# A change to a kernel

A Trainium2 kernel in raw Bass. Each change is traced through the code before it is run; then its result is given, and at the end why.

## The inputs

From the reference program:

~~~python
kernel_name = 'mk_perceiver_d1_seqx_r4_5efe26'
~~~

The reference program's inputs, by name, type and shape:

~~~text
x: float32 [1, 256, 512]
ctx_2048: float32 [1, 4096, 512]
mask_BxS2_bk0: bool [1, 4096]
L0_attn_w_qkv: float32 [512, 1536]
L0_attn_w_out: float32 [512, 512]
L0_attn_q_gain: float32 [16]
L0_ffn_gate_w: float32 [512, 64]
L0_ffn_gate_proj_w: float32 [64, 512, 192]
L0_ffn_up_proj_w: float32 [64, 512, 192]
L0_ffn_down_proj_w: float32 [64, 192, 512]
~~~

## The kernel

This version passes the check below. Parts that the changes do not touch are left out, as marked.

~~~python
import numpy as np
import concourse.bass as bass
from concourse import mybir
# ... lines 4 to 9 stand in the diff
ACT = mybir.ActivationFunctionType
AX = mybir.AxisListType
P = 128
TOK, D = 256, 512
TH = TOK // P
DC = D // P
# ... lines 16 to 21 left out
EXP_N, TOPK, INTER = 64, 8, 192
TEAM = 4
TEAMS = EXP_N // TEAM
BLK = P // TEAM
RING = 4
LAPS = TEAMS // RING
EARLY = 3
FIXED = EARLY * TEAM
LATE = TEAMS - EARLY
# ... lines 31 to 34 left out
XSCALE = float(1.0 / np.sqrt(np.float32(D)))
BIG = 1e30
LOWEST = -3.0e38
def perceiver(nc, x, ctxm, mask, w_qkv, w_out, q_gain, gate_w, gate_proj, up_proj, down_proj,
              rope_cs, out):
    es = ExitStack()
    with es:
        def sb(name, shape, dt=F32):
            return es.enter_context(nc.sbuf_tensor(name, shape, dt))
        def sem(name):
            return es.enter_context(nc.semaphore(name))
        psum = es.enter_context(nc.psum_tensor("psum", [P, 8, 512], F32))
        bank = [psum[:, i, :] for i in range(8)]
# ... lines 48 to 58 stand in the diff
        col_i = sb("col_i", [P, 1])
        row8 = sb("row8", [NG, NG])
        x_sb = sb("x_sb", [P, TH, D])
        xn = sb("xn", [P, TH, D])
        xnT = sb("xnT", [P, DC, TOK])
# ... lines 64 to 73 left out
        col_b = sb("col_b", [EXP_N, 1], BF16)
        pick = sb("pick", [NG, NG])
        pick_b = sb("pick_b", [NG, NG], BF16)
        after = sb("after", [NG, 1])
        before = sb("before", [NG, 1])
        plan = sb("plan", [1, 16], I32)
        any_valid = sb("any_valid", [P, 1])
        GU_W = DC * INTER
        DOWN_AT = 2 * GU_W
        TAIL_AT = DOWN_AT + D
        SLOT_W = TAIL_AT + D // 2
        TEAM_W = TEAM * SLOT_W
        store = sb("store", [P, RING * TEAM_W + 7168])
        def carver(at, end):
            pos = [at]
            def carve(shape, dt=F32):
                n = int(np.prod(shape[1:])) * (4 if dt == F32 else 2) // 4
                assert pos[0] + n <= end, (pos, n, end)
                a = store[:, pos[0]:pos[0] + n]
                pos[0] += n
                if dt != F32:
                    a = a.bitcast(dt)
                names = "abcd"[:len(shape) - 1]
                if len(names) > 1:
                    a = a.rearrange(f"p ({' '.join(names)}) -> p {' '.join(names)}",
                                    **{k: v for k, v in zip(names[:-1], shape[1:])})
                return a
            return carve
        ring = [store[:, r * TEAM_W:(r + 1) * TEAM_W].rearrange("p (e n) -> p e n", e=TEAM) for r in range(RING)]
        LAST = EARLY * TEAM_W
        END = RING * TEAM_W + 7168
        carve = carver(LAST - TEAM_W, LAST)
        probs = carve([P, TH, 2, GRP])
        probsT = carve([P, TH, 2, KC, P])
        o_acc = carve([P, TH, D])
        carve = carver(LAST, END)
        wqkv_sb = carve([P, DC, 3 * D])
        wout_sb = carve([P, DC, D])
        ctx = carve([P, 2, KC, D])
        ctxT = carve([P, 2, DC, GRP])
        carve = carver(LAST + DC * 4 * D, END)
        squares = carve([P, TH, 2 * D])
        rot = carve([P, 4, 256])
        qk_n = carve([P, TH, 2 * D])
        v_sb = carve([P, TH, D])
        qkT = carve([P, HG, 2 * TOK])
        carve = carver(LAST, LAST + DC * 3 * D)
        s_probs = carve([P, 2, 4, 3 * P])
        s_probsT = carve([P, 3, 4, P])
# ... lines 123 to 149 stand in the diff
        m_grp = sb("m_grp", [P, 2, TH])
        m_diff = sb("m_diff", [P, TH])
        nbias = sb("nbias", [P, TH])
        alpha = sb("alpha", [P, TH])
        r_sum = sb("r_sum", [P, TH, 2])
        r_pair = sb("r_pair", [P, TH])
        l_run = sb("l_run", [P, TH])
# ... lines 157 to 162 stand in the diff
        head_ss = sb("head_ss", [P, TH, 2 * HEADS])
        head_r = sb("head_r", [P, TH, 2 * HEADS])
        head_t = sb("head_t", [P, TH, 2 * HEADS])
        s_max = sb("s_max", [P, 2, TH * 4])
        s_nmax = sb("s_nmax", [P, 2, TH * 4])
        logits = sb("logits", [P, TH, EXP_N])
        top8 = sb("top8", [P, TH, 8])
        cut = sb("cut", [P, TH, EXP_N])
        ntop = sb("ntop", [P, TH])
        rsum = sb("rsum", [P, TH])
        turns = sb("turns", [1, EXP_N], I32)
        cnt_i = sb("cnt_i", [1, TEAMS], I32)
        rounds = sb("rounds", [1, TEAMS], I32)
# ... lines 176 to 187 left out
        s_xnt = sem("normedT_in_psum")
# ... lines 189 to 191 left out
        s_t = sem("ctxT_in_psum")
        s_ta = sem("ctxT_copied_act")
        s_td = sem("ctxT_copied_dve")
# ... lines 195 to 207 left out
        s_tables = sem("tables_ready")
# ... lines 209 to 228 left out
        s_x2 = sem("x2_ready")
        s_lg = sem("logits_in_psum")
        s_tv = sem("top_values_ready")
        s_ex = sem("router_exp_ready")
# ... lines 233 to 238 stand in the diff
        s_xp = sem("third_parts_ready")
        s_trn = sem("turn_table_ready")
        s_lst = sem("turn_lists_in_psum")
        s_cnt = sem("turns_and_rounds_ready")
# ... lines 243 to 249 stand in the diff
        s_xg = sem("gathered_in_psum")
        s_xgc = sem("gathered_ready")
        s_w = [sem(f"weights_loaded_{r}") for r in range(RING)]
        s_gu = sem("gate_up_in_psum")
        s_si = sem("silu_ready")
        s_h = sem("hidden_ready")
# ... lines 256 to 262 stand in the diff
        y_half = (psum[:, 6, D // 2:], psum[:, 7, 0:D // 2])
        y_whole = psum[:, 6:8, :].rearrange("p b n -> p (b n)")[:, D // 2:D // 2 + D]
        QK_BANKS = (6, 7, 0, 1)
        PT_BANKS = (6, 7, 0)
        class Chain:
            def __init__(self, eng, s, base=0):
                self.eng, self.s, self.base, self.n = eng, s, base, 0
            def step(self, ins, wait=True):
                self.n += 1
                ins.then_inc(self.s, 1)
                if wait:
                    self.wait()
            def wait(self):
                self.eng.wait_ge(self.s, self.base + self.n)
        ctx_rows = ctxm[0].rearrange("(g c p) d -> g p c d", g=NG, p=P)
        @block.sync
        def _(sp):
            sp.dma_start(mask_u8[:, :], mask[0].rearrange("(g n) -> g n", g=NG)).then_inc(s_mask, 16)
            sp.dma_start(x_sb[:, :, :], x[0].rearrange("(h p) d -> p h d", p=P)).then_inc(s_x, 16)
            sp.dma_start(wqkv_sb, w_qkv.rearrange("(p c) n -> p c n", c=DC)).then_inc(s_wq, 16)
            sp.wait_ge(s_plan, 1)
            n = sp.value_load(plan[0:1, 15:16], min_val=1, max_val=NG // 2)
            with sp.Fori(0, n) as i:
                pair = [sp.value_load(plan[0:1, bass.ds(i * 2 + j, 1)], min_val=0, max_val=NG - 1) for j in range(2)]
                sp.wait_ge(s_o, 2 * i + 2)
                for j, g in enumerate(pair):
                    sp.dma_start(ctx[:, j], ctx_rows[g]).then_inc(s_ctx[j], 16)
            sp.dma_start(wout_sb, w_out.rearrange("(c p) n -> p c n", c=DC)).then_inc(s_wo, 16)
            sp.dma_start(gate_sb[:, :, :], gate_w.rearrange("(p c) n -> p c n", c=DC)).then_inc(s_gw, 16)
            def team_of(q):
                return [sp.value_load(turns[0:1, bass.ds(q * TEAM + j, 1)], min_val=0, max_val=EXP_N - 1) for j in range(TEAM)]
            def load_team(team, r):
                for j, e in enumerate(team):
                    lane = ring[r][:, j]
                    for dst, src in ((lane[:, 0:GU_W], gate_proj[bass.ds(e, 1)].rearrange("e (p c) n -> p (e c n)", c=DC)),
# ... lines 298 to 301 left out
                        sp.dma_start(dst, src).then_inc(s_w[r], 16)
# ... lines 303 to 307 left out
            sp.wait_ge(s_cnt, 2)
            load_team(team_of(EARLY), EARLY)
            done = sp.alloc_register("sp_done")
            sp.reg_mov(done, 0)
            def reload(q, r):
                count = sp.value_load(rounds[0:1, bass.ds(q - RING, 1)], min_val=1, max_val=TOK // BLK)
                sp.reg_add(done, done, count)
                team = team_of(q)
                sp.wait_ge(s_y, sp.snap(done))
                load_team(team, r)
            with sp.Fori(1, LAPS) as lap:
# ... lines 319 to 325 left out
        def _(pool):
            ch = Chain(pool, s_gpc)
            ch.step(pool.memset(ident[:, :], 0.0), wait=False)
            ch.step(pool.memset(ones_b[:, :], 1.0), wait=False)
            ch.step(pool.memset(ident_b[:, :], 0.0), wait=False)
            ch.step(pool.memset(causal_b[:, :, :], 0.0), wait=False)
            ch.step(pool.memset(later_b[:, :, :], 1.0), wait=True)
            pool.affine_select(out=ident[:, :], in_=ident[:, :], compare_op=ALU.not_equal, fill=1.0,
                               base=0, pattern=[[-1, P]], channel_multiplier=1).then_inc(s_const, 1)
            pool.affine_select(out=later_b[:, :, :], in_=later_b[:, :, :], compare_op=ALU.is_gt, fill=0.0,
                               base=0, pattern=[[-P, TH], [1, TOK]], channel_multiplier=-1).then_inc(s_const, 1)
            pool.iota(col_i[:, :], pattern=[[0, 1]], base=0, channel_multiplier=1,
                      allow_small_or_imprecise_dtypes=True).then_inc(s_const, 1)
            pool.iota(row8[:, :], pattern=[[1, NG]], base=0, channel_multiplier=0,
                      allow_small_or_imprecise_dtypes=True).then_inc(s_const, 1)
            pool.affine_select(out=ident_b[:, :], in_=ident_b[:, :], compare_op=ALU.not_equal, fill=1.0,
                               base=0, pattern=[[-1, P]], channel_multiplier=1).then_inc(s_tables, 1)
# ... lines 343 to 349 stand in the diff
                      allow_small_or_imprecise_dtypes=True).then_inc(s_tables, 1)
            ch.step(pool.iota(order_col[:, :], pattern=[[0, 1]], base=0, channel_multiplier=-1,
                              allow_small_or_imprecise_dtypes=True))
            pool.iota(order_col[0:FIXED, :], pattern=[[0, 1]], base=FIXED * AHEAD, channel_multiplier=-AHEAD,
                      allow_small_or_imprecise_dtypes=True).then_inc(s_tables, 1)
            pool.iota(turn_row[:, 0:FIXED], pattern=[[1, FIXED]], base=0, channel_multiplier=0,
                      allow_small_or_imprecise_dtypes=True).then_inc(s_tables, 1)
            pairs = turn_row[:, FIXED:EXP_N - TEAM].rearrange("p (m k j) -> p m k j", k=2, j=TEAM)
            for k, (base, stride) in enumerate(((FIXED, TEAM), (EXP_N - TEAM, -TEAM))):
                pool.iota(pairs[:, :, k], pattern=[[stride, LATE // 2], [1, TEAM]], base=base, channel_multiplier=0,
# ... lines 360 to 396 stand in the diff
            yi, vi = y.bitcast(I32), v.bitcast(I32)
            ch.step(dve.tensor_scalar(yi, vi, 1, None, ALU.logical_shift_right))
            ch.step(dve.tensor_scalar(yi, yi, -1.0, float(0x5F3759DF), ALU.mult, ALU.add))
            for _ in range(3):
                ch.step(dve.tensor_tensor(t, y, y, ALU.mult))
                ch.step(dve.scalar_tensor_tensor(t, t, -0.5, v, ALU.mult, ALU.mult))
                ch.step(dve.scalar_tensor_tensor(y, t, 1.5, y, ALU.add, ALU.mult))
        def half_norm(dve, ch, h):
# ... lines 405 to 407 left out
            ch.step(dve.tensor_scalar(v, meanvar[:, h, 1:2], EPS_LN, float(1 << 26), ALU.add, ALU.mult))
            zi = z.bitcast(I32)
            ch.step(dve.tensor_scalar(zi, v.bitcast(I32), 1, None, ALU.logical_shift_right))
            ch.step(dve.tensor_scalar(zi, zi, -1.0, float(0x5F3759DF - (1 << 31)), ALU.mult, ALU.add))
            for c in (3.0, 12.0, 768.0):
                ch.step(dve.tensor_scalar(u, z, z, v, ALU.mult, ALU.mult))
                ch.step(dve.tensor_scalar(z, u, c, z, ALU.subtract, ALU.mult))
            dve.tensor_scalar(xn[:, h, :], x_sb[:, h, :], meanvar[:, h, 0:1], z,
                              ALU.subtract, ALU.mult).then_inc(s_xn, 1)
        def transpose_half(pe, b, h):
            for c in range(DC):
                last = pe.transpose(bank[b][:, c * P:(c + 1) * P], xn[:, h, c::DC], ident[:, :])
            last.then_inc(s_xnt, 1)
        def half_of_xnT(h):
            return xnT[:, :, h * P:(h + 1) * P]
        def chunks(b):
            return bank[b].rearrange("p (c t) -> p c t", c=DC)
# ... lines 425 to 430 stand in the diff
            ch.step(dve.memset(alpha[:, :], 0.0), wait=False)
            ch.step(dve.memset(l_run[:, :], 0.0), wait=False)
            ch.step(dve.memset(m_run[:, :], LOWEST), wait=False)
            dve.wait_ge(s_const, 4)
            ch.step(dve.tensor_copy(col_b[:, :], col_i[0:EXP_N, :]), wait=False)
            dve.wait_ge(s_mask, 16)
            ch.step(dve.tensor_reduce(flag[:, :], mask_u8[:, :], AX.X, ALU.max))
            dve.tensor_copy(flag_b[:, :], flag[:, :]).then_inc(s_flag, 1)
            ch.step(dve.tensor_scalar(bias8[:, :], mask_u8[:, :], 1.0, BIG, ALU.subtract, ALU.mult))
            dve.wait_ge(s_pos, 1)
            ch.step(dve.tensor_scalar(after[:, :], col_i[0:NG, :], bank[2][0:NG, 1:2], bank[2][0:NG, 0:1], ALU.add, ALU.subtract))
            ch.step(dve.tensor_scalar(before[:, :], bank[2][0:NG, 0:1], after[:, :], flag[:, :], ALU.subtract, ALU.mult))
            ch.step(dve.tensor_scalar(pick[:, :], row8[:, :], after[:, :], before[:, :], ALU.subtract, ALU.is_equal))
            dve.tensor_copy(pick_b[:, :], pick[:, :]).then_inc(s_pick, 1)
            ch.step(dve.tensor_scalar(any_valid[:, :], bank[2][:, 1:2], 1.0, None, ALU.min), wait=False)
            ch.step(dve.memset(plan[:, :], 0))
            half_n = plan[0:1, 15:16]
            ch.step(dve.tensor_scalar(half_n, bank[2][0:1, 1:2], 1.0, None, ALU.add))
# ... lines 449 to 455 left out
            for h in range(TH):
                dve.wait_ge(s_xnt, h + 1)
# ... lines 458 to 461 left out
            with dve.Fori(0, n) as i:
                lc = Chain(dve, s_dvl, base=i * STEPS)
                for h in range(TH):
                    dve.wait_ge(s_o, 2 * i + h + 1)
                    dve.scalar_tensor_tensor(o_acc[:, h], o_acc[:, h], alpha[:, h:h + 1], bank[4 + 2 * h],
                                             ALU.mult, ALU.add).then_inc(s_oc, 1)
                for j in range(2):
                    dve.tensor_scalar(bias_g[:, j], bias8[:, :], pick[:, bass.ds(2 * i + j, 1)], None,
                                      ALU.mult).then_inc(s_bias, 1)
                def copy_ctxT(j):
                    for c in (1, 3):
                        dve.wait_ge(s_t, 2 * DC * i + DC * j + c + 1)
                        dve.tensor_copy(ctxT[:, j, c], bank[c]).then_inc(s_td, 1)
                def first_max(h):
# ... lines 476 to 478 left out
                    lc.step(dve.tensor_tensor(m_low[:, hs], m_run[:, hs], m_grp[:, 0, hs], ALU.max), wait=False)
                def second_max(h):
# ... lines 481 to 483 left out
                    dve.tensor_scalar(nbias[:, hs], m_grp[:, 1, hs], m_low[:, hs], -XSCALE, ALU.max, ALU.mult).then_inc(s_nb, 1)
                    lc.step(dve.tensor_tensor(m_new[:, hs], m_low[:, hs], m_grp[:, 1, hs], ALU.max))
                    dve.tensor_tensor(m_diff[:, hs], m_run[:, hs], m_new[:, hs], ALU.subtract).then_inc(s_md, 1)
# ... lines 487 to 498 left out
                lc.step(dve.tensor_copy(m_run[:, :], m_new[:, :]), wait=False)
                dve.wait_ge(s_al, 2 * i + 2)
                lc.step(dve.tensor_tensor(l_old[:, :], l_run[:, :], alpha[:, :], ALU.mult), wait=False)
# ... lines 502 to 507 left out
            for h in range(TH):
                ch.step(dve.scalar_tensor_tensor(x_sb[:, h], o_acc[:, h], a_scale[:, h:h + 1], x_sb[:, h],
                                                 ALU.mult, ALU.add), wait=False)
            ch.wait()
            for h in range(TH):
                dve.wait_ge(s_o, 2 * n + h + 1)
                dve.scalar_tensor_tensor(x_sb[:, h], bank[4 + 2 * h], o_scale[:, h:h + 1], x_sb[:, h],
                                         ALU.mult, ALU.add).then_inc(s_x1, 1)
                dve.wait_ge(s_x1, h + 1)
                half_norm(dve, ch, h)
            dve.wait_ge(s_xnt, TH + 2)
            dve.tensor_copy(half_of_xnT(1), chunks(7)).then_inc(s_xnd, 1)
            dve.wait_ge(s_small, 32)
            for h in range(TH):
# ... lines 522 to 526 left out
                for j in range(2):
                    ch.step(dve.tensor_tensor(
# ... lines 529 to 531 left out
                        ALU.mult), wait=False)
                ch.wait()
                even = qk_n[:, h].rearrange("p (a d) -> p a d", d=2 * HD)
                t1, t2 = even[:, :, 0:HD // 2], even[:, :, HD // 2:HD]
                cos = cs_sb[:, h, 0, :].unsqueeze(1).to_broadcast([P, HEADS, HD // 2])
                sin = cs_sb[:, h, 1, :].unsqueeze(1).to_broadcast([P, HEADS, HD // 2])
                parts = [rot[:, n].rearrange("p (a d) -> p a d", d=HD // 2) for n in range(4)]
                for dst, t, f in zip(parts, (t1, t2, t1, t2), (cos, sin, sin, cos)):
                    ch.step(dve.tensor_tensor(dst, t, f, ALU.mult), wait=False)
                ch.wait()
                ch.step(dve.tensor_tensor(t1, parts[0], parts[1], ALU.subtract), wait=False)
                dve.tensor_tensor(t2, parts[2], parts[3], ALU.add).then_inc(s_rot, 1)
                ch.wait()
# ... lines 545 to 547 left out
            def row_max(g):
                b = g % 2
                dve.wait_ge(s_sc, 4 * g + 4)
                ch.step(dve.tensor_reduce(s_max[:, b, 4:8], psum[:, 2:6, 0:2 * P], AX.X, ALU.max), wait=False)
                ch.step(dve.tensor_reduce(s_max[:, b, 0:4], psum[:, 2:6, 2 * P:3 * P], AX.X, ALU.max))
                dve.tensor_scalar(s_nmax[:, b, :], s_max[:, b, :], -1.0, None, ALU.mult).then_inc(s_nm, 1)
            row_max(0)
            for g in range(HG):
# ... lines 556 to 558 left out
                    dve.wait_ge(s_spt, 3 * g + j + 1)
                    dve.tensor_copy(s_probsT[:, j], bank[PT_BANKS[j]].rearrange("p (r t) -> p r t", r=4)).then_inc(s_spd, 1)
                if g + 1 < HG:
                    row_max(g + 1)
# ... lines 563 to 569 stand in the diff
                dve.wait_ge(s_x2, h + 1)
# ... lines 571 to 628 stand in the diff
            dve.reg_mov(step, 0)
            with dve.Fori(0, TEAMS) as q:
                count = dve.value_load(rounds[0:1, bass.ds(q, 1)], min_val=1, max_val=TOK // BLK)
                with dve.Fori(0, count):
                    v = dve.snap(step)
                    dve.wait_ge(s_ap, v + 2)
                    dve.wait_ge(s_xg, v + 1)
                    dve.wait_ge(s_mx, v + 1)
                    write_pick()
                    dve.wait_ge(s_si, v + 1)
                    dve.tensor_tensor(hid[:, 0:MAIN_I], silu[:, 0:MAIN_I], bank[0][:, INTER:INTER + MAIN_I], ALU.mult)
                    dve.tensor_tensor(hid_tails, silu[:, MAIN_I:].unsqueeze(1).to_broadcast([P, 2, TAIL_I]),
                                      bank[0][:, INTER + MAIN_I:2 * INTER].unsqueeze(1).to_broadcast([P, 2, TAIL_I]),
                                      ALU.mult).then_inc(s_h, 1)
# ... lines 643 to 650 stand in the diff
                dve.tensor_tensor(x_sb[:, h], x_sb[:, h], bank[4 + h], ALU.add).then_inc(s_fin, 1)
        @block.scalar
        def _(act):
            act.dma_start(cs_sb[:, :, :, :], rope_cs.rearrange("(h p) a d -> p h a d", p=P)).then_inc(s_small, 16)
            act.dma_start(gain_sb[:, :], q_gain.partition_broadcast(P)).then_inc(s_small, 16)
            act.wait_ge(s_plan, 1)
            n = act.value_load(plan[0:1, 15:16], min_val=1, max_val=NG)
            with act.Fori(0, n) as i:
                def copy_ctxT(j):
                    for c in (0, 2):
                        act.wait_ge(s_t, 2 * DC * i + DC * j + c + 1)
                        act.activation(ctxT[:, j, c], bank[c], ACT.Copy).then_inc(s_ta, 1)
                def exps(h):
                    act.wait_ge(s_nb, 2 * i + h + 1)
                    for j in range(2):
                        act.activation(probs[:, h, j], bank[4 + 2 * h + j], ACT.Exp, bias=nbias[:, h:h + 1], scale=XSCALE,
                                       accum_out=r_sum[:, h, j:j + 1]).then_inc(s_p, 1)
                def decay(h):
                    act.wait_ge(s_md, 2 * i + h + 1)
                    act.activation(alpha[:, h:h + 1], m_diff[:, h:h + 1], ACT.Exp, scale=XSCALE).then_inc(s_al, 1)
                def copy_probsT(h):
                    act.wait_ge(s_pt, 4 * i + 2 * h + 1)
                    act.activation(probsT[:, h, 0], bank[2 * h].rearrange("p (k t) -> p k t", k=KC), ACT.Copy).then_inc(s_pta, 1)
# ... lines 674 to 681 left out
            act.wait_ge(s_xnt, TH + 1)
            act.activation(half_of_xnT(0), chunks(5), ACT.Copy).then_inc(s_xna, 1)
            for h in range(TH):
                for j in range(2):
                    act.wait_ge(s_qkv, 2 * h + j + 1)
                    act.activation(squares[:, h, j * D:(j + 1) * D], bank[3 * h + j], ACT.Square).then_inc(s_sq, 1)
            for h in range(TH):
                act.wait_ge(s_qkv, 2 * TH + h + 1)
                act.activation(v_sb[:, h], bank[3 * h + 2], ACT.Copy).then_inc(s_v, 1)
            for g in (0, 2):
                act.wait_ge(s_qkp, g + 1)
                act.activation(qkT[:, g, :], bank[QK_BANKS[g]], ACT.Copy).then_inc(s_qka, 1)
# ... lines 694 to 704 left out
            for g in range(HG):
# ... lines 706 to 708 left out
                act.activation(s_probsT[:, 0], bank[PT_BANKS[0]].rearrange("p (r t) -> p r t", r=4), ACT.Copy).then_inc(s_spa, 1)
                if g + 1 < HG:
                    self_exp(g + 1)
            act.wait_ge(s_xnt, 2 * TH + 1)
            act.activation(half_of_xnT(0), chunks(6), ACT.Copy).then_inc(s_xna, 1)
            for h in range(TH):
                act.wait_ge(s_xn, 4 + h + 1)
# ... lines 716 to 730 stand in the diff
                count = act.value_load(rounds[0:1, bass.ds(q, 1)], min_val=1, max_val=TOK // BLK)
                with act.Fori(0, count):
                    v = act.snap(step)
                    act.wait_ge(s_gu, v + 1)
                    act.activation(silu, bank[0][:, 0:INTER], ACT.Silu).then_inc(s_si, 1)
# ... lines 736 to 742 stand in the diff
            pe.wait_ge(s_const, 4)
            pe.wait_ge(s_flag, 1)
            pe.matmul(bank[2][0:NG, 0:1], later_b[0:NG, 0, 0:NG], flag_b[:, :], start=True, stop=True)
            pe.matmul(bank[2][:, 1:2], ones_b[0:NG, :], flag_b[:, :], start=True, stop=True).then_inc(s_pos, 1)
            pe.wait_ge(s_pick, 1)
            pe.matmul(bank[3][0:1, 0:NG], col_b[0:NG, :], pick_b[:, :], start=True, stop=True).then_inc(s_list, 1)
# ... lines 749 to 752 left out
            n = pe.value_load(plan[0:1, 15:16], min_val=1, max_val=NG // 2)
            pe.wait_ge(s_xnd, TH)
            with pe.Fori(0, n) as i:
                def transpose_ctx(j):
                    pe.wait_ge(s_ctx[j], 16 * (i + 1))
                    for c in range(DC):
                        for k in range(KC):
                            last = pe.transpose(bank[c][:, k * P:(k + 1) * P], ctx[:, j, k, c::DC], ident[:, :])
                        last.then_inc(s_t, 1)
                def scores(j, h):
                    b = bank[4 + 2 * h + j]
                    pe.matmul(b, ones_b[0:NG, :], bias_g[:, j], start=True, stop=False)
                    for c in range(DC):
                        if h == 0:
                            pe.wait_ge(s_td if c % 2 else s_ta, 4 * i + 2 * j + c // 2 + 1)
                        last = pe.matmul(b, xnT[:, c, h * P:(h + 1) * P], ctxT[:, j, c], start=False, stop=(c == DC - 1))
# ... lines 769 to 797 left out
            pe.wait_ge(s_tables, 3)
# ... lines 799 to 842 left out
            for g in range(HG):
# ... lines 844 to 859 left out
                for at, left in ((0, lambda k, head: v_sb[:, k, head]), (TOK, lambda k, head: ones_f[:, :])):
                    for dst, j, k in ((0, 2, 0), (P, 0, 0), (P, 1, 1)):
                        for r in range(4):
                            head = slice((4 * g + r) * HD, (4 * g + r + 1) * HD)
                            last = pe.matmul(bank[1][r * HD:(r + 1) * HD, at + dst:at + dst + P], left(k, head),
# ... lines 865 to 868 left out
            for h in range(TH):
                for c in range(DC):
                    last = pe.matmul(bank[4 + h], xnT[:, c, h * P:(h + 1) * P], wout_sb[:, c, :],
                                     start=(c == 0), stop=(c == DC - 1))
# ... lines 873 to 877 left out
            for h in range(TH):
                if h == 0:
                    pe.wait_ge(s_xna, 2)
# ... lines 881 to 920 stand in the diff
                pe.wait_ge(s_w[r], 16 * 5 * TEAM * loads)
                count = pe.value_load(rounds[0:1, bass.ds(q, 1)], min_val=1, max_val=TOK // BLK)
                with pe.Fori(0, count):
                    v = pe.snap(step)
                    pe.wait_ge(s_xgc, v + 1)
                    for c in range(DC):
                        for e in range(TEAM):
                            quarter = slice(e * BLK, (e + 1) * BLK)
                            w = ring[r][:, e, 0:DOWN_AT].rearrange("p (g c n) -> p g c n", g=2, c=DC)
                            last = pe.matmul(bank[0][quarter, 0:2 * INTER], xs[:, c, quarter], w[:, :, c, :],
# ... lines 931 to 937 stand in the diff
                        last = pe.transpose(bank[2][:, h * P:(h + 1) * P], mix_t[:, h].rearrange("p e s -> p (e s)"), ident[:, :])
                    last.then_inc(s_mtp, 1)
                    pe.wait_ge(s_h, v + 1)
# ... lines 941 to 947 stand in the diff
                        for half in range(2):
                            for e in range(TEAM):
                                quarter = slice(e * BLK, (e + 1) * BLK)
                                rows = slice(0, P) if k == 0 else slice(half * TAIL_I, (half + 1) * TAIL_I)
                                at = TAIL_AT if k else DOWN_AT + half * (D // 2)
                                last = pe.matmul(y_half[half][quarter, :], hidT[rows, k, quarter],
                                                 ring[r][rows, e, at:at + D // 2], start=(k == 0), stop=(k == 1))
                    last.then_inc(s_y, 1)
                    pe.reg_add(step, step, 1)
# ... lines 957 to 963 stand in the diff
        'L0_ffn_gate_proj_w', 'L0_ffn_up_proj_w', 'L0_ffn_down_proj_w']
def kernel(**inputs):
    import numpy as _np
# ... lines 967 to 976 left out
    theta = _np.arange(TOK, dtype=_np.float32)[:, None] * inv_freq[None, :]
    arrays["rope_dram"] = _np.stack([_np.cos(theta), _np.sin(theta)], axis=1).astype(_np.float32)
    args.append(nc.dram_tensor("rope_dram", (TOK, 2, HD // 2), _mybir.dt.float32, kind="ExternalInput").ap())
    args.append(nc.dram_tensor("out_0_dram", (1, TOK, D), _mybir.dt.float32, kind="ExternalOutput").ap())
# ... lines 981 to 983 left out
~~~

## The check

Each version is built for the chip and then run in the instruction-level simulator with its race detector on. The run must end, and the outputs must be finite and agree with the reference within bounds. A version can fail by a data race, a semaphore race, a deadlock, NaN or inf, wrong values, a read of memory that it has not written, or a refusal by the build. The simulator fills memory that was never written with NaN and refuses most reads of bytes that still belong to an earlier tile. The race detector takes semaphore waits and drains, with what follows from them, as order. Queue order serves between TensorE's matmuls and transposes, except in the row-tile case below; on another engine it does not order a compute instruction's write after an earlier compute instruction's read, whatever the distance. It also counts as data races, when nothing orders them, two engines on one PSUM bank and 32-partition quadrant, reads included; two matmuls from different row tiles of one tiling mode into one bank and quadrant; and two Pool instructions in which different Q7 cores both read or both write the same 16 partitions, the cores being counted from each operand's start partition. A wait on an engine's compute instruction covers its earlier compute instructions. Most reads of SBUF or PSUM bytes last written under another tensor's name are refused, padding included.

## Change 1, to the kernel above

~~~diff
--- before.py
+++ after.py
@@ -4,6 +4,7 @@
 from contextlib import ExitStack
 F32 = mybir.dt.float32
 BF16 = mybir.dt.bfloat16
+F32R = mybir.dt.float32r
 I32 = mybir.dt.int32
 U8 = mybir.dt.uint8
 ALU = mybir.AluOpType
@@ -48,11 +49,10 @@
         ident = sb("ident", [P, P])
         ident_b = sb("ident_b", [P, P], BF16)
         causal_b = sb("causal_b", [P, 3, P], BF16)
-        blk_c = sb("blk_c", [P, TH, 1])
         order_row = sb("order_row", [EXP_N, EXP_N])
         order_col = sb("order_col", [EXP_N, 1])
         turn_row = sb("turn_row", [EXP_N, EXP_N])
-        slot_row = sb("slot_row", [P, BLK])
+        slot_no = sb("slot_no", [P, TOK // BLK, BLK])
         ones_b = sb("ones_b", [P, P], BF16)
         ones_f = sb("ones_f", [P, HD])
         later_b = sb("later_b", [P, TH, TOK], BF16)
@@ -123,27 +123,28 @@
         y_inv = carve([P, TOK])
         carve = carver(RING * TEAM_W, END)
         xparts = carve([P, TH, 3, DC, P], BF16)
-        chosen = carve([P, TH, EXP_N])
+        rest = carve([P, TH, DC, P])
         size_key = carve([P, 1])
         size_keys = carve([P, EXP_N])
         larger = carve([P, EXP_N])
         place = carve([P, 1])
-        size_b = carve([P, 2], BF16)[:, 0:1]
-        turn_b = carve([P, EXP_N], BF16)
+        size = carve([P, 1])
+        turn = carve([P, EXP_N])
         chosen_b = carve([P, TH, EXP_N], BF16)
         rexp = carve([P, TH, EXP_N])
-        rw = carve([P, TH, EXP_N])
-        rank = carve([P, TH, EXP_N])
+        rw_rank = carve([P, 2, TH, EXP_N])
+        rw, rank = rw_rank[:, 0], rw_rank[:, 1]
+        turned = carve([P, 2, TH, EXP_N])
+        flipped = carve([P, 2, TH, P])
         pick_t = carve([P, TH, TEAM, BLK], BF16)
+        pick_0 = carve([P, TH, TEAM, BLK], BF16)
         apart = carve([P, TH, TEAM, BLK])
         mix_t = carve([P, TH, TEAM, BLK])
-        mixT = carve([P, TOK])
         xs = carve([P, DC, P])
         silu = carve([P, INTER])
         hid = carve([P, 2 * P])
         hid_tails = hid[:, P:].rearrange("p (h n) -> p h n", h=2)
         hidT = carve([P, 2, P])
-        y_slot = carve([P, D])
         m_run = sb("m_run", [P, TH])
         m_low = sb("m_low", [P, TH])
         m_new = sb("m_new", [P, TH])
@@ -157,6 +158,9 @@
         l_old = sb("l_old", [P, TH])
         o_scale = sb("o_scale", [P, TH])
         a_scale = sb("a_scale", [P, TH])
+        place_T = sb("place_T", [P, TOK], F32R)
+        y_parts = sb("y_parts", [P, 2, D], F32R)
+        w_slot = sb("w_slot", [P, 1])
         cs_sb = sb("cs_sb", [P, TH, 2, HD // 2])
         gain_sb = sb("gain_sb", [P, HEADS])
         gate_sb = sb("gate_sb", [P, DC, EXP_N])
@@ -233,6 +237,12 @@
         s_ch = sem("chosen_ready")
         s_rw = sem("router_weights_ready")
         s_rank = sem("ranks_in_psum")
+        s_num = sem("sizes_in_psum")
+        s_flp = sem("tables_flipped_in_psum")
+        s_flc = sem("tables_flipped")
+        s_tnp = sem("tables_in_turn_order_in_psum")
+        s_tn = sem("tables_in_turn_order")
+        s_pk0 = sem("first_pick_written")
         s_xp1 = sem("first_parts_ready")
         s_xr1 = sem("first_rest_ready")
         s_xp2 = sem("second_parts_ready")
@@ -243,7 +253,6 @@
         s_rk = sem("rank_table_ready")
         s_ap = sem("rank_less_slot_ready")
         s_pk = sem("pick_written")
-        s_gpr = sem("ranks_moved_on")
         s_mx = sem("mix_written")
         s_mtp = sem("mixT_in_psum")
         s_mt = sem("mixT_ready")
@@ -256,7 +265,9 @@
         s_htp = sem("hiddenT_in_psum")
         s_ht = sem("hiddenT_ready")
         s_y = sem("expert_out_in_psum")
-        s_yc = sem("expert_out_copied")
+        s_ws = sem("slot_weight_ready")
+        s_yh = sem("weighted_out_first_part")
+        s_yl = sem("weighted_out_second_part")
         s_mm = sem("outputs_mixed")
         s_fin = sem("result_ready")
         block = es.enter_context(nc.Block())
@@ -343,7 +354,6 @@
             pool.affine_select(out=causal_b[:, 1:3, :], in_=causal_b[:, 1:3, :], compare_op=ALU.is_ge, fill=-BIG,
                                base=0, pattern=[[0, 2], [-1, P]], channel_multiplier=1).then_inc(s_tables, 1)
             pool.memset(ones_f[:, :], 1.0).then_inc(s_tables, 1)
-            pool.memset(blk_c[:, :, :], float(BLK)).then_inc(s_tables, 1)
             pool.iota(order_row[:, FIXED:], pattern=[[-1, EXP_N - FIXED]], base=-FIXED, channel_multiplier=0,
                       allow_small_or_imprecise_dtypes=True).then_inc(s_tables, 1)
             pool.iota(order_row[:, 0:FIXED], pattern=[[-AHEAD, FIXED]], base=FIXED * AHEAD, channel_multiplier=0,
@@ -360,37 +370,41 @@
                           allow_small_or_imprecise_dtypes=True).then_inc(s_tables, 1)
             pool.iota(turn_row[:, EXP_N - TEAM:], pattern=[[1, TEAM]], base=FIXED + LATE // 2 * TEAM, channel_multiplier=0,
                       allow_small_or_imprecise_dtypes=True).then_inc(s_tables, 1)
-            pool.iota(slot_row[:, :], pattern=[[1, BLK]], base=0, channel_multiplier=0,
+            pool.iota(slot_no[:, :, :], pattern=[[BLK, TOK // BLK], [1, BLK]], base=1, channel_multiplier=0,
                       allow_small_or_imprecise_dtypes=True).then_inc(s_tables, 1)
-            pool.wait_ge(s_tables, 12)
-            pool.wait_ge(s_cnt, 2)
+            for part, ready, done in ((0, s_xp1, s_xr1), (1, s_xp2, s_xp)):
+                for h in range(TH):
+                    pool.wait_ge(ready, h + 1)
+                    if part == 0:
+                        pool.tensor_tensor(rest[:, h], xn[:, h].rearrange("p (q c) -> p c q", c=DC),
+                                           xparts[:, h, 0], ALU.subtract).then_inc(done, 1)
+                    else:
+                        pool.tensor_tensor(xparts[:, h, 2], rest[:, h], xparts[:, h, 1], ALU.subtract).then_inc(done, 1)
+            pool.wait_ge(s_tables, 11)
             pool.wait_ge(s_rk, 1)
             pool.wait_ge(s_rw, 1)
+            pool.wait_ge(s_cnt, 2)
             step = pool.alloc_register("pool_step")
             pool.reg_mov(step, 0)
-            slots = slot_row[:, :].unsqueeze(1).to_broadcast([P, TH, BLK])
-            def over_slots(table, e):
-                return table[:, :, bass.ds(e, 1)].to_broadcast([P, TH, BLK])
-            with pool.Fori(0, TEAMS) as q:
-                team = [pool.value_load(turns[0:1, bass.ds(q * TEAM + j, 1)], min_val=0, max_val=EXP_N - 1) for j in range(TEAM)]
+            def rounds_of(q, table):
                 count = pool.value_load(rounds[0:1, bass.ds(q, 1)], min_val=1, max_val=TOK // BLK)
-                with pool.Fori(0, count):
+                cols = bass.ds(q * TEAM, TEAM)
+                def over_slots(t):
+                    return t[:, :, cols].unsqueeze(3).to_broadcast([P, TH, TEAM, BLK])
+                with pool.Fori(0, count) as r:
                     v = pool.snap(step)
+                    slots = slot_no[:, bass.ds(r, 1), :].unsqueeze(1).to_broadcast([P, TH, TEAM, BLK])
                     pool.wait_ge(s_pk, v + 1)
-                    pool.wait_ge(s_gpr, v + 1)
-                    for j, e in enumerate(team):
-                        last = pool.tensor_tensor(apart[:, :, j], over_slots(rank, e), slots, ALU.subtract)
-                    last.then_inc(s_ap, 1)
+                    pool.tensor_tensor(apart, over_slots(table[:, 1]), slots, ALU.subtract).then_inc(s_ap, 1)
                     pool.wait_ge(s_pk, v + 2)
                     pool.wait_ge(s_mtp, v + 1)
-                    for j, e in enumerate(team):
-                        last = pool.tensor_tensor(mix_t[:, :, j], pick_t[:, :, j], over_slots(rw, e), ALU.mult)
-                    last.then_inc(s_mx, 1)
-                    for j, e in enumerate(team):
-                        left = rank[:, :, bass.ds(e, 1)]
-                        last = pool.tensor_tensor(left, left, blk_c[:, :, :], ALU.subtract)
-                    last.then_inc(s_gpr, 1)
+                    pool.tensor_tensor(mix_t, pick_t, over_slots(table[:, 0]), ALU.mult).then_inc(s_mx, 1)
                     pool.reg_add(step, step, 1)
+            with pool.Fori(0, EARLY) as q:
+                rounds_of(q, rw_rank)
+            pool.wait_ge(s_tn, 1)
+            with pool.Fori(EARLY, TEAMS) as q:
+                rounds_of(q, turned)
             pool.wait_ge(s_pk, pool.snap(step) + 1)
             pool.tensor_tensor(apart, apart, apart, ALU.subtract).then_inc(s_ap, 1)
         def inverse_root(dve, ch, y, v, t):
@@ -425,6 +439,8 @@
         @block.vector
         def _(dve):
             ch = Chain(dve, s_dve)
+            dve.memset(place_T[:, :].bitcast(F32), 0.0).then_inc(s_mt, 1)
+            dve.memset(y_parts[:, :, :].bitcast(F32), 0.0).then_inc(s_yl, 1)
             for h in range(TH):
                 dve.memset(bank[4 + 2 * h], 0.0).then_inc(s_o, 1)
             ch.step(dve.memset(o_acc, 0.0), wait=False)
@@ -563,7 +579,6 @@
                 dve.wait_ge(s_pv, g + 1)
                 ch.step(dve.reciprocal(y_inv, bank[1][:, TOK:2 * TOK]))
                 dve.tensor_tensor(xnT[:, g, :], bank[1][:, 0:TOK], y_inv, ALU.mult).then_inc(s_yn, 1)
-            rest = xn
             for h in range(TH):
                 dve.wait_ge(s_op, h + 1)
                 dve.tensor_tensor(x_sb[:, h], x_sb[:, h], bank[4 + h], ALU.add).then_inc(s_x2, 1)
@@ -571,58 +586,46 @@
                 half_norm(dve, ch, h)
             dve.wait_ge(s_xnt, 2 * TH + 2)
             dve.tensor_copy(half_of_xnT(1), chunks(7)).then_inc(s_xnd, 1)
-            for h in range(TH):
-                dve.wait_ge(s_xp1, h + 1)
-                dve.wait_ge(s_xnt, 2 * TH + h + 1)
-                dve.tensor_tensor(rest[:, h].rearrange("p (q c) -> p c q", c=DC), xn[:, h].rearrange("p (q c) -> p c q", c=DC),
-                                  xparts[:, h, 0], ALU.subtract).then_inc(s_xr1, 1)
-            dve.wait_ge(s_lg, 1)
-            ch.step(dve.tensor_copy(logits[:, :, :], bank[0][:, 0:TH * EXP_N].rearrange("p (h e) -> p h e", h=TH)))
-            for h in range(TH):
-                ch.step(dve.max(top8[:, h], logits[:, h]), wait=False)
-            ch.wait()
-            dve.tensor_scalar(ntop[:, :], top8[:, :, 0], -1.0, None, ALU.mult).then_inc(s_tv, 1)
-            for h in range(TH):
-                ch.step(dve.match_replace(cut[:, h], top8[:, h], logits[:, h], LOWEST), wait=False)
-            ch.wait()
-            ch.step(dve.tensor_tensor(chosen, cut[:, :, :], logits[:, :, :], ALU.not_equal))
-            dve.tensor_copy(chosen_b, chosen).then_inc(s_ch, 1)
-            dve.wait_ge(s_tables, 12)
+            dve.memset(pick_t, 0.0).then_inc(s_pk, 1)
+            dve.memset(mix_t, 0.0).then_inc(s_mtp, 1)
+            for h in range(TH):
+                dve.wait_ge(s_lg, h + 1)
+                ch.step(dve.tensor_copy(logits[:, h], bank[h][:, 0:EXP_N]))
+                ch.step(dve.max(top8[:, h], logits[:, h]))
+                dve.tensor_scalar(ntop[:, h:h + 1], top8[:, h, 0:1], -1.0, None, ALU.mult).then_inc(s_tv, 1)
+                ch.step(dve.match_replace(cut[:, h], top8[:, h], logits[:, h], LOWEST))
+                dve.tensor_tensor(chosen_b[:, h], cut[:, h], logits[:, h], ALU.not_equal).then_inc(s_ch, 1)
+            dve.wait_ge(s_ch, 2)
+            dve.wait_ge(s_ex, 2)
+            ch.step(dve.tensor_tensor(rexp, rexp, chosen_b, ALU.mult))
+            ch.step(dve.tensor_reduce(rsum[:, :], rexp, AX.X, ALU.add))
+            ch.step(dve.reciprocal(rsum[:, :], rsum[:, :]))
+            dve.tensor_tensor(rw, rexp, rsum[:, :].unsqueeze(2).to_broadcast([P, TH, EXP_N]), ALU.mult).then_inc(s_rw, 1)
             dve.wait_ge(s_rank, 1)
-            n_col, n_row = bank[2][0:EXP_N, 0:1], bank[2][0:EXP_N, EXP_N:2 * EXP_N]
+            dve.scalar_tensor_tensor(rank, bank[2][:, 0:TH * EXP_N].rearrange("p (h e) -> p h e", h=TH), 1.0,
+                                     chosen_b, ALU.add, ALU.mult).then_inc(s_rk, 1)
+            dve.wait_ge(s_tables, 11)
+            dve.wait_ge(s_rk, 1)
+            dve.tensor_tensor(pick_0, rank[:, :, 0:TEAM].unsqueeze(3).to_broadcast([P, TH, TEAM, BLK]),
+                              slot_no[:, 0:1, :].unsqueeze(1).to_broadcast([P, TH, TEAM, BLK]), ALU.is_equal).then_inc(s_pk0, 1)
+            dve.wait_ge(s_num, 1)
+            n_col, n_row = bank[3][0:EXP_N, 0:1], bank[3][0:EXP_N, EXP_N:2 * EXP_N]
             ch.step(dve.tensor_scalar(size_key[0:EXP_N], n_col, float(EXP_N), order_col[:, :], ALU.mult, ALU.add), wait=False)
             ch.step(dve.scalar_tensor_tensor(size_keys[0:EXP_N], n_row, float(EXP_N), order_row[:, :], ALU.mult, ALU.add), wait=False)
-            ch.step(dve.tensor_copy(size_b[0:EXP_N], n_col))
+            ch.step(dve.tensor_copy(size[0:EXP_N], n_col))
             ch.step(dve.tensor_scalar(larger[0:EXP_N], size_keys[0:EXP_N], size_key[0:EXP_N], None, ALU.is_gt))
             ch.step(dve.tensor_reduce(place[0:EXP_N], larger[0:EXP_N], AX.X, ALU.add))
-            dve.tensor_scalar(turn_b[0:EXP_N], turn_row[:, :], place[0:EXP_N],
-                              None, ALU.is_equal).then_inc(s_trn, 1)
-            ch.step(dve.scalar_tensor_tensor(rank, bank[1][:, 0:TH * EXP_N].rearrange("p (h e) -> p h e", h=TH), 1.0,
-                                             chosen, ALU.add, ALU.mult))
-            dve.tensor_scalar(rank, rank, 1.0, None, ALU.subtract).then_inc(s_rk, 1)
+            dve.tensor_scalar(turn[0:EXP_N], turn_row[:, :], place[0:EXP_N], None, ALU.is_equal).then_inc(s_trn, 1)
             dve.wait_ge(s_lst, 1)
-            dve.tensor_copy(turns[:, :], bank[3][0:1, 0:EXP_N]).then_inc(s_cnt, 1)
-            ch.step(dve.tensor_reduce(cnt_i[:, :], bank[3][0:1, EXP_N:2 * EXP_N].rearrange("p (q e) -> p q e", e=TEAM), AX.X, ALU.max))
+            lists = bank[1][0:1, 0:2 * EXP_N]
+            ch.step(dve.tensor_reduce(cnt_i[:, :], lists[:, EXP_N:].rearrange("p (q e) -> p q e", e=TEAM), AX.X, ALU.max))
             ch.step(dve.tensor_scalar(cnt_i[:, :], cnt_i[:, :], float(BLK - 1), None, ALU.add))
             ch.step(dve.tensor_scalar(cnt_i[:, :], cnt_i[:, :], BLK.bit_length() - 1, None, ALU.arith_shift_right))
             dve.tensor_scalar(rounds[:, :], cnt_i[:, :], 1.0, None, ALU.max).then_inc(s_cnt, 1)
-            dve.memset(mixT, 0.0).then_inc(s_mt, 1)
-            dve.memset(y_slot, 0.0).then_inc(s_yc, 1)
-            dve.memset(pick_t, 0.0).then_inc(s_pk, 1)
-            dve.memset(mix_t, 0.0).then_inc(s_mtp, 1)
-            dve.memset(hid, 0.0).then_inc(s_gpr, 1)
-            dve.wait_ge(s_xp2, 2)
-            for h in range(TH):
-                dve.tensor_tensor(xparts[:, h, 2], rest[:, h].rearrange("p (q c) -> p c q", c=DC),
-                                  xparts[:, h, 1], ALU.subtract).then_inc(s_xp, 1)
-            dve.wait_ge(s_ex, 2)
-            ch.step(dve.tensor_tensor(rexp, rexp, chosen, ALU.mult))
-            ch.step(dve.tensor_reduce(rsum[:, :], rexp, AX.X, ALU.add))
-            ch.step(dve.reciprocal(rsum[:, :], rsum[:, :]))
-            dve.tensor_tensor(rw, rexp, rsum[:, :].unsqueeze(2).to_broadcast([P, TH, EXP_N]), ALU.mult).then_inc(s_rw, 1)
+            dve.tensor_copy(turns[:, :], lists[:, 0:EXP_N]).then_inc(s_cnt, 1)
             def write_pick():
                 dve.tensor_scalar(pick_t, apart, 0.0, None, ALU.is_equal).then_inc(s_pk, 1)
-            dve.wait_ge(s_pk, 1)
+            dve.wait_ge(s_cnt, 2)
             dve.wait_ge(s_ap, 1)
             write_pick()
             step = dve.alloc_register("dve_step")
@@ -643,8 +646,11 @@
                     dve.wait_ge(s_htp, v + 1)
                     dve.tensor_copy(hidT, bank[1][:, 0:2 * P].rearrange("p (k s) -> p k s", k=2)).then_inc(s_ht, 1)
                     dve.wait_ge(s_mtp, v + 2)
+                    dve.tensor_reduce(w_slot[:, :], bank[2][:, 0:TOK], AX.X, ALU.add).then_inc(s_ws, 1)
                     dve.wait_ge(s_y, v + 1)
-                    dve.tensor_copy(mixT, bank[2][:, 0:TOK]).then_inc(s_mt, 1)
+                    dve.tensor_scalar(place_T[:, :], bank[2][:, 0:TOK], 0.0, None, ALU.not_equal).then_inc(s_mt, 1)
+                    dve.wait_ge(s_yh, v + 1)
+                    dve.scalar_tensor_tensor(y_parts[:, 1], y_whole, w_slot[:, :], y_parts[:, 0], ALU.mult, ALU.subtract).then_inc(s_yl, 1)
                     dve.reg_add(step, step, 1)
             for h in range(TH):
                 dve.wait_ge(s_mm, h + 1)
@@ -716,15 +722,19 @@
                 act.activation(xparts[:, h, 0], xn[:, h].rearrange("p (q c) -> p c q", c=DC), ACT.Copy).then_inc(s_xp1, 1)
             for h in range(TH):
                 act.wait_ge(s_xr1, h + 1)
-                act.activation(xparts[:, h, 1], xn[:, h].rearrange("p (q c) -> p c q", c=DC), ACT.Copy).then_inc(s_xp2, 1)
-            act.wait_ge(s_tv, 1)
-            for h in range(TH):
+                act.activation(xparts[:, h, 1], rest[:, h], ACT.Copy).then_inc(s_xp2, 1)
+            for h in range(TH):
+                act.wait_ge(s_tv, h + 1)
                 act.activation(rexp[:, h], logits[:, h], ACT.Exp, bias=ntop[:, h:h + 1]).then_inc(s_ex, 1)
             def copy_gathered():
                 act.activation(xs, bank[3].rearrange("p (c s) -> p c s", c=DC), ACT.Copy).then_inc(s_xgc, 1)
-            act.wait_ge(s_cnt, 2)
+            act.wait_ge(s_flp, 1)
+            act.activation(flipped[0:EXP_N], bank[7][0:EXP_N, :].rearrange("p (a h t) -> p a h t", a=2, h=TH), ACT.Copy).then_inc(s_flc, 1)
             act.wait_ge(s_xg, 1)
             copy_gathered()
+            act.wait_ge(s_tnp, 1)
+            act.activation(turned, bank[6][:, 0:4 * EXP_N].rearrange("p (a h e) -> p a h e", a=2, h=TH), ACT.Copy).then_inc(s_tn, 1)
+            act.wait_ge(s_cnt, 2)
             step = act.alloc_register("act_step")
             act.reg_mov(step, 0)
             with act.Fori(0, TEAMS) as q:
@@ -736,7 +746,8 @@
                     act.wait_ge(s_xg, v + 2)
                     copy_gathered()
                     act.wait_ge(s_y, v + 1)
-                    act.activation(y_slot, y_whole, ACT.Copy).then_inc(s_yc, 1)
+                    act.wait_ge(s_ws, v + 1)
+                    act.activation(y_parts[:, 0], y_whole, ACT.Copy, scale=w_slot[:, :]).then_inc(s_yh, 1)
                     act.reg_add(step, step, 1)
         @block.tensor
         def _(pe):
@@ -881,40 +892,54 @@
                 else:
                     pe.wait_ge(s_xnd, TH + 2)
                 for c in range(DC):
-                    last = pe.matmul(bank[0][:, h * EXP_N:(h + 1) * EXP_N], xnT[:, c, h * P:(h + 1) * P], gate_sb[:, c, :],
+                    last = pe.matmul(bank[h][:, 0:EXP_N], xnT[:, c, h * P:(h + 1) * P], gate_sb[:, c, :],
                                      start=(c == 0), stop=(c == DC - 1))
-            last.then_inc(s_lg, 1)
-            pe.wait_ge(s_ch, 1)
+                last.then_inc(s_lg, 1)
+            def mix(start=False, stop=False):
+                for h in range(TH):
+                    for part in range(2):
+                        last = pe.matmul(bank[4 + h], place_T[:, h * P:(h + 1) * P], y_parts[:, part],
+                                         start=start and part == 0, stop=stop and part == 1)
+                    if stop:
+                        last.then_inc(s_mm, 1)
+            pe.wait_ge(s_mt, 1)
+            pe.wait_ge(s_yl, 1)
+            mix(start=True)
+            pe.wait_ge(s_ch, 2)
             for q in range(TH):
                 for h in range(q + 1):
-                    pe.matmul(bank[1][:, q * EXP_N:(q + 1) * EXP_N], later_b[:, h, q * P:(q + 1) * P], chosen_b[:, h],
-                              start=(h == 0), stop=(h == q))
-            for dst, left, right in ((bank[2][0:EXP_N, EXP_N:2 * EXP_N], lambda h: ones_b[:, 0:EXP_N], lambda h: chosen_b[:, h]),
-                                     (bank[2][0:EXP_N, 0:1], lambda h: chosen_b[:, h], lambda h: ones_b[:, 0:1])):
+                    last = pe.matmul(bank[2][:, q * EXP_N:(q + 1) * EXP_N], later_b[:, h, q * P:(q + 1) * P], chosen_b[:, h],
+                                     start=(h == 0), stop=(h == q))
+            last.then_inc(s_rank, 1)
+            for dst, left, right in ((bank[3][0:EXP_N, EXP_N:2 * EXP_N], lambda h: ones_b[:, 0:EXP_N], lambda h: chosen_b[:, h]),
+                                     (bank[3][0:EXP_N, 0:1], lambda h: chosen_b[:, h], lambda h: ones_b[:, 0:1])):
                 for h in range(TH):
                     last = pe.matmul(dst, left(h), right(h), start=(h == 0), stop=(h == TH - 1))
-            last.then_inc(s_rank, 1)
-            pe.wait_ge(s_trn, 1)
-            pe.matmul(bank[3][0:1, 0:EXP_N], col_b[:, :], turn_b[0:EXP_N], start=True, stop=True)
-            pe.matmul(bank[3][0:1, EXP_N:2 * EXP_N], size_b[0:EXP_N], turn_b[0:EXP_N], start=True, stop=True).then_inc(s_lst, 1)
-            def gather():
+            last.then_inc(s_num, 1)
+            for a, ready in ((0, s_rw), (1, s_rk)):
+                pe.wait_ge(ready, 1)
+                for h in range(TH):
+                    last = pe.transpose(bank[7][0:EXP_N, (a * TH + h) * P:(a * TH + h + 1) * P], rw_rank[:, a, h], ident[:, :])
+            last.then_inc(s_flp, 1)
+            def gather(chosen_slots):
                 for c in range(DC):
                     for k, (part, h) in enumerate((part, h) for part in range(3) for h in range(TH)):
-                        last = pe.matmul(bank[3][:, c * P:(c + 1) * P], xparts[:, h, part, c, :], pick_t[:, h],
-                                         start=(k == 0), stop=(k == 3 * TH - 1))
+                        last = pe.matmul(bank[3][:, c * P:(c + 1) * P],
+                                         xparts[:, h, part, c, :], chosen_slots[:, h], start=(k == 0), stop=(k == 3 * TH - 1))
                 last.then_inc(s_xg, 1)
-            def mix(start=False, stop=False):
+            pe.wait_ge(s_xp, 2)
+            pe.wait_ge(s_pk0, 1)
+            pe.wait_ge(s_trn, 1)
+            gather(pick_0)
+            pe.matmul(bank[1][0:1, 0:EXP_N], col_i[0:EXP_N, :], turn[0:EXP_N], start=True, stop=True)
+            pe.matmul(bank[1][0:1, EXP_N:2 * EXP_N], size[0:EXP_N], turn[0:EXP_N], start=True, stop=True).then_inc(s_lst, 1)
+            pe.wait_ge(s_flc, 1)
+            for a in range(2):
                 for h in range(TH):
-                    last = pe.matmul(bank[4 + h], mixT[:, h * P:(h + 1) * P], y_slot, start=start, stop=stop)
-                    if stop:
-                        last.then_inc(s_mm, 1)
+                    at = (a * TH + h) * EXP_N
+                    last = pe.matmul(bank[6][:, at:at + EXP_N], flipped[0:EXP_N, a, h], turn[0:EXP_N], start=True, stop=True)
+            last.then_inc(s_tnp, 1)
             pe.wait_ge(s_cnt, 2)
-            pe.wait_ge(s_mt, 1)
-            pe.wait_ge(s_yc, 1)
-            mix(start=True)
-            pe.wait_ge(s_xp, 2)
-            pe.wait_ge(s_pk, 2)
-            gather()
             step = pe.alloc_register("pe_step")
             pe.reg_mov(step, 0)
             def team_rounds(q, r, loads):
@@ -931,7 +956,7 @@
                                              start=(c == 0), stop=(c == DC - 1))
                     last.then_inc(s_gu, 1)
                     pe.wait_ge(s_pk, v + 3)
-                    gather()
+                    gather(pick_t)
                     pe.wait_ge(s_mx, v + 1)
                     pe.wait_ge(s_mt, v + 1)
                     for h in range(TH):
@@ -941,7 +966,7 @@
                     for k in range(2):
                         last = pe.transpose(bank[1][:, k * P:(k + 1) * P], hid[:, k * P:(k + 1) * P], ident[:, :])
                     last.then_inc(s_htp, 1)
-                    pe.wait_ge(s_yc, v + 1)
+                    pe.wait_ge(s_yl, v + 1)
                     mix()
                     pe.wait_ge(s_ht, v + 1)
                     for k in range(2):
@@ -957,7 +982,7 @@
             with pe.Fori(0, LAPS) as lap:
                 for r in range(RING):
                     team_rounds(lap * RING + r, r, lap + 1)
-            pe.wait_ge(s_yc, pe.snap(step) + 1)
+            pe.wait_ge(s_yl, pe.snap(step) + 1)
             pe.wait_ge(s_mt, pe.snap(step) + 1)
             mix(stop=True)
 _INS = ['x', 'ctx_2048', 'mask_BxS2_bk0', 'L0_attn_w_qkv', 'L0_attn_w_out', 'L0_attn_q_gain', 'L0_ffn_gate_w',
~~~

### Trace

1. Hunks in order.
   - F32R is added.
   - `blk_c` and `slot_row` go; `slot_no` [128,8,32] arrives.
   - The last carve gains `rest`, `size`, `turn`, `rw_rank`, `turned`, `flipped`, `pick_0` and loses `chosen`, `size_b`, `turn_b`, `mixT`, `y_slot`.
   - `place_T`, `y_parts` (F32R) and `w_slot` are new SBUF tensors.
   - Semaphores: `s_gpr` and `s_yc` go; `s_num`, `s_flp`, `s_flc`, `s_tnp`, `s_tn`, `s_pk0`, `s_ws`, `s_yh`, `s_yl` come.
   - Pool takes over the split of `xn` and runs two round loops over `rw_rank`, then `turned`.
   - DVE: early memsets, logits per half, ranks without the subtract of 1, new loop tail.
   - ACT: copies of `flipped` and `turned`, and a weighted `y_parts[:, 0]`.
   - PE: logits in banks 0 and 1, ranks in 2, sizes in 3, flips in 7, lists in 1, turned tables in 6, `mix` with two parts.

2. Space. Carve words: xparts 1536, rest 1024 (2560), keys through `turn` 195 (2755), chosen_b 64, rexp 128, rw_rank 256, turned 256, flipped 512 (3971), pick_t 128, pick_0 128, apart 256, mix_t 256 (4739), xs 512, silu 192, hid 256, hidT 256: 5955 of 7168. Outside, growth is about 5.5 KiB. The store is 176128 bytes and the visible tensors bring it near 202000 of about 212992; lines 64 to 73 are left out, so the total cannot be closed. Several KiB appear free.

3. Does the table count still fit? Increments of `s_tables`: ident_b, causal_b, ones_f (3), order_row twice (5), order_col (6), turn_row start (7), two `pairs` (9), end (10), slot_no (11). `wait_ge(s_tables, 11)` matches, and PE's wait for 3 still covers ones_f.

4. Does dropping `memset(hid)` expose unwritten bytes? `hid[:, 0:MAIN_I]` and `hid_tails` (h=2, n=64) write columns 0 to 127 and 128 to 255 before the transpose. With MAIN_I 128 and TAIL_I 64, all 256 are covered on 128 partitions.

5. Aliases. The new carve overlies squares, rot, qk_n, v_sb, qkT, ctx and ctxT. The moved `memset(pick_t)` and `memset(mix_t)` touch words 40835 on and 41347 on, which held qk_n and v_sb. They follow `dve.wait_ge(s_xnt, 2 * TH + 2)`, a PE instruction after attention. Pool's `rest` follows `s_xp1`, which ACT raises after `s_xn` of the last norm. Both are ordered.

6. Logits. PE writes bank 0, then bank 1, each with its own `s_lg`; DVE reads bank 0 while PE is on bank 1 or 4 and 5. `ch.step` waits separate copy, max and match_replace. ACT waits `s_tv` h+1. PE waits `s_ch` 2 before ranks. `mix(start=True)` on banks 4 and 5 comes after DVE's read of `bank[4 + h]`, since `s_xnd` TH+2 is behind it on DVE.

7. Setup order, sought as a deadlock. PE: s_rank, s_num; waits s_rw, s_rk; flips into bank 7; waits s_xp, s_pk0, s_trn; gather; lists; waits s_flc; turned; waits s_cnt. DVE gives s_rw, then after s_rank gives s_rk, pick_0, then after s_num gives s_trn, then after s_lst s_cnt 1 and 2. ACT follows s_flp, s_xg, s_tnp, s_cnt. Pool needs only ACT for xp. Every wait has an earlier source; there is no cycle.

8. Bank conflicts in setup. Bank 3 is read by DVE for sizes; PE's gather overwrites it only after `s_trn`, behind those reads. Bank 1's lists are read before `s_cnt` reaches 2, which PE awaits. Bank 6 is read by ACT for `turned` after `copy_gathered`, so `s_xgc` 1 does not cover that read. Does y in round 0 collide? PE waits `s_h` 1, DVE waits `s_si` 1, and ACT's Silu comes after the `turned` copy. Covered.

9. Meaning. `rank` is now (earlier+1)·chosen, unchosen 0, and `slot_no` starts at 1, so an unchosen token never equals a slot. Slots at r=0 are 1..32, at r=7 225..256. Early turns are experts 0 to 11 in natural order, so `rw_rank` columns q·4 serve q=0..2. `turned` is flipped transposed times one-hot `turn`, giving turn order for q=3..15. Ranks are small integers in fp32, copied by one-hot products.

10. Operand rules. pick_0, apart and mix_t use three free dimensions, within the three 3-D patterns the Trainium skill's page on DVE scalar operands gives for tensor_tensor. Pool touches SBUF only. `scalar_tensor_tensor` for ranks and for `y_parts[:, 1]` takes one PSUM tensor each. The K=64 matmuls for the lists and the turned tables start at partition 0, one row tile per bank.

11. Picks by hand. memset makes s_pk 1; Pool v=0 writes apart (s_ap 1); DVE writes pick (s_pk 2); Pool waits s_pk 2 and s_mtp 1, writes mix_t (s_mx 1). Pool v=1 writes apart (s_ap 2). DVE v=0 waits s_ap 2, s_xg 1, s_mx 1 and writes (s_pk 3); PE's gather waits s_pk 3. At v=5: s_ap 7, s_xg 6, s_mx 6, s_pk 8. At the last v=T-1, Pool's closing subtract gives s_ap T+1, which DVE awaits. `s_gpr` ordered Pool's rank decrement, which is gone with it.

12. Tail of the loop. PE v transposes into bank 2 after s_mt v+1, then s_mtp v+2. DVE reduces to `w_slot` (s_ws v+1). PE waits s_yl v+1, mixes the old parts, writes y, raises s_y v+1. ACT waits s_y and s_ws, writes part 0 (s_yh). DVE writes place_T after s_y, then waits s_yh before reading banks 6 and 7, so ACT and DVE do not share them. PE's next y write is behind s_yl v+2.

13. Is `w_slot` overwritten in round v+1 while DVE's earlier read is unordered? Queue order would not serve. PE waits s_pk v+4, raised by write_pick after that read; its transposes raise s_mtp v+3, which DVE awaits before the reduce. The read of fresh `w_slot` on DVE is behind s_yh, which ACT raised after s_ws. Part 0's rewrite by ACT waits s_y, behind PE's s_yl wait: also ordered.

14. Values of the mix. Each slot row holds at most one token, so the row sum is its weight; place_T is 0 or 1, and part 1 is w·y minus part 0, so the two sum to w·y despite F32R rounding. Only part 0 of the first `mix` has start; `stop` and `s_mm` come at the last. By the PSUM page of the Trainium skill a start clears the `has_written` bits of its whole bank on the quadrants it writes, not the data, and banks 4 and 5 get no other start after it. The first mix reads zeros memset through an F32 bitcast of the same tensors, hence written. Whether the builder wants F32R operands written only as F32R, the Trainium skill does not say.

15. Weighing. No count, order or bank fault was found. What remains is possible refusal over F32R or the unseen space total. The riskiest new access is the rewrite of `w_slot` and `y_parts`; `pe.wait_ge(s_yl, v + 1)` and `dve.wait_ge(s_yh, v + 1)` are among the waits that close it, and for DVE's own read of `w_slot` it is the `s_pk` and `s_mtp` waits of step 13. The forecast is a pass.

Verdict before the run: it passes the check (chance of passing: 80 in 100).

### Result

The version passed the check. It also gave the right result on a Trainium2 chip.

## Why change 1 passed

A near version failed with a data race:

~~~text
RaceCondition: Single-core race (core 0)
WRITE(store) without proper synchronization with prior op WRITE(store) which is Pool instruction #18, but this WRITE is only synchronized with Pool instructions through #14.
Prior Instruction I-914 :  PL Memset out=[dt.bfloat16@store_set+81670:[[88064, 128], [1, 256]]] mode=Const constant=0  update:S[pick_written]++1
Current Instruction I-1188 : DVE TensorCopy wait:S[ctxT_in_psum]>=R[DVE_tmp_1185] out=[dt.float32@store_set+40448:[[44032, 128], [1, 512]]] in=[dt.float32@psum_set+512:[[4096, 128], [1, 512]]]  update:S[ctxT_copied_dve]++1
~~~

From that version to this one:

~~~diff
--- before.py
+++ after.py
@@ -355,6 +355,4 @@
                                base=0, pattern=[[0, 2], [-1, P]], channel_multiplier=1).then_inc(s_tables, 1)
             pool.memset(ones_f[:, :], 1.0).then_inc(s_tables, 1)
-            pool.memset(pick_t, 0.0).then_inc(s_pk, 1)
-            pool.memset(mix_t, 0.0).then_inc(s_mtp, 1)
             pool.iota(order_row[:, FIXED:], pattern=[[-1, EXP_N - FIXED]], base=-FIXED, channel_multiplier=0,
                       allow_small_or_imprecise_dtypes=True).then_inc(s_tables, 1)
@@ -409,5 +407,5 @@
                 rounds_of(q, turned)
             pool.wait_ge(s_pk, pool.snap(step) + 1)
-            pool.memset(apart, 0.0).then_inc(s_ap, 1)
+            pool.tensor_tensor(apart, apart, apart, ALU.subtract).then_inc(s_ap, 1)
         def inverse_root(dve, ch, y, v, t):
             yi, vi = y.bitcast(I32), v.bitcast(I32)
@@ -589,4 +587,6 @@
             dve.wait_ge(s_xnt, 2 * TH + 2)
             dve.tensor_copy(half_of_xnT(1), chunks(7)).then_inc(s_xnd, 1)
+            dve.memset(pick_t, 0.0).then_inc(s_pk, 1)
+            dve.memset(mix_t, 0.0).then_inc(s_mtp, 1)
             for h in range(TH):
                 dve.wait_ge(s_lg, h + 1)
~~~

The weak place is the shared `store`. `pick_t` starts at word 40835 and takes 128 words; `mix_t` covers 41347 to 41602. `ctxT` runs from 39936 to 44032, and in attention `qk_n` and `v_sb` lie over the same words.

The near version zeroed both on Pool right after `ones_f`. Its message names the pair: the Pool memset at bf16 offset 81670 (word 40835) and the DVE copy of 512 words from 40448, so 40835 to 40959 are written twice. DVE was ordered with Pool only through #14, while the memset was #18; nothing made it land before the context copy. Had it landed later, it would have zeroed part of `ctxT`.

Here the memsets stand on DVE after `dve.wait_ge(s_xnt, 2 * TH + 2)`. PE raises that count after attention, and a wait on an engine's compute instruction covers its earlier compute instructions, so PE's reads of those words are past. The earlier passing kernel also cleared `pick_t` and `mix_t` late on DVE.

The deciding rule, that two engines' writes to the same bytes need a semaphore wait to order them, comes from the check and the message. The near version also ended with a memset of `apart`; the message says nothing of that line, and it was not run alone. This version ran correctly on the chip.

The trace in hindsight. Step 5 decided it: it placed both memsets over `qk_n` and `v_sb` and closed them by the `s_xnt` wait, though step 15 ranked `w_slot` and `y_parts` riskier.

Step 2 is false at "about 5.5 KiB": `place_T` 1024, `y_parts` 4096, `slot_no` 1024 and `w_slot` 4 bytes, less 136, make 6012 bytes. Its carve sum of 5955 words recounts right; the full total rested on left-out lines.

Step 10 stretched a page on the Vector engine to `apart` and `mix_t`, which run on Pool. The result settles that doubt, the space total and the builder's acceptance of the F32R memsets.

To carry over. When a change moves the first clearing of a buffer carved from shared storage to another engine or an earlier point, work out its word range, list the earlier tenants of those words, and find the wait that puts the clearing after their last write and read.
